# A change to a kernel

A Trainium2 kernel in raw Bass. Each change is traced through the code before it is run; then its result is given, and at the end why.

## The inputs

From the reference program:

~~~python
kernel_name = 'mk_gnn_preln_d1_gnn_r8_49c34e'
_drawn_inputs = setup_inputs
def setup_inputs(seed: int=0):
    np.random.seed(seed)
    _w = jnp.asarray
    def _rec_inputs():
        import jax
        import jax.numpy as jnp
        _gk = jax.random.key(seed)
        x = -0.000202 + 1 * jax.random.normal(jax.random.fold_in(_gk, 1), (12500, 128), jnp.float32)
        _s = jax.random.randint(jax.random.fold_in(_gk, 2), (200000,), 0, 12500, jnp.int32)
        _d = jax.random.randint(jax.random.fold_in(_gk, 3), (200000,), 0, 12500, jnp.int32)
        _loop = jnp.arange(12500, dtype=jnp.int32)
        src = jnp.concatenate([_s, _d, _loop])
        dst = jnp.concatenate([_d, _s, _loop])
        _o = jnp.argsort(dst, stable=True)
        src = src[_o]
        dst = dst[_o]
        edge_attr_64 = 0.000155561 + 1.00019 * jax.random.normal(jax.random.fold_in(_gk, 11), (412500, 64), jnp.float32)
        return (x, src, dst, edge_attr_64)
    x, src, dst, edge_attr_64 = _rec_inputs()
    def _L0_gnn_setup():
        import jax, jax.numpy as jnp
        import numpy as np
        N_NODES, N_EDGES = (6250, 75000)
        NODE_DIM, EDGE_DIM = (128, 64)
        H, HD = (4, 32)
        key = jax.random.key(seed)
        k = jax.random.split(key, 6)
        node_features = jax.random.normal(k[0], (N_NODES, NODE_DIM), jnp.float32)
        edge_indices = jax.random.randint(k[1], (2, N_EDGES), 0, N_NODES, jnp.int32)
        edge_features = jax.random.normal(k[2], (N_EDGES, EDGE_DIM), jnp.float32)
        W_node = jax.random.normal(k[3], (H * HD, NODE_DIM), jnp.float32) / np.sqrt(NODE_DIM).astype(np.float32)
        W_edge = jax.random.normal(k[4], (H * HD, EDGE_DIM), jnp.float32) / np.sqrt(EDGE_DIM).astype(np.float32)
        a = jax.random.normal(k[5], (H, 3 * HD), jnp.float32)
        return {'node_features': node_features, 'edge_indices': edge_indices, 'edge_features': edge_features, 'W_node': W_node, 'W_edge': W_edge, 'a': a}
    _L0_gnn_all = _L0_gnn_setup()
    _L0_gnn_in = {k: v for k, v in _L0_gnn_all.items() if k in ('W_node', 'W_edge', 'a')}
    del _L0_gnn_all
    return {'x': x, 'src': src, 'dst': dst, 'edge_attr_64': edge_attr_64, 'L0_gnn_W_node': _L0_gnn_in['W_node'], 'L0_gnn_W_edge': _L0_gnn_in['W_edge'], 'L0_gnn_a': _L0_gnn_in['a']}
def setup_inputs(seed=0):
    import zlib
    import numpy as np
    out = dict(_drawn_inputs(seed))
    spreads = {}
    factors = {}
    for name, (base, spread) in spreads.items():
        noise = np.random.default_rng([zlib.crc32(name.encode()), seed]).standard_normal(out[name].shape)
        drawn = base * np.exp(spread * noise) if base else spread * noise
        out[name] = jnp.asarray(drawn.astype(out[name].dtype))
    for name, factor in factors.items():
        out[name] = (out[name] * factor).astype(out[name].dtype)
    return out
~~~

## The kernel

This version passes the check below. Parts that the changes do not touch are left out, as marked.

~~~python
import concourse.bass as bass
from concourse import mybir
from contextlib import ExitStack
P = 128
N = 12500
E = 412500
D = 128
H = 4
HD = 32
K = 64
W = 98
NP = P * W
T = 3224
KB = 13
BLOCKS = T // KB
PAIRS2 = BLOCKS // 2
SLOTS = 4
HB = HD + 1
VAL = H * HB
ROW = VAL + H
COL = KB + 1
CL = 512
CE = P * T // CL
SENTINEL = 16000
BIG = 2.0 ** 126
EPS = 1e-5
NG = 7
STEPS = W // NG
UN = 8
ITERS = BLOCKS // UN
RING = 8
PIECES = 8
PT = T // PIECES
def graph_attention_kernel(nc, x, x_t, src, dstf, dst16, lasts, ends, first, ea, w_node, w_node_t, a_blk, we2,
                           ident_c, centre_c, cols_c, out):
    fp32, bf16, i32, i16 = mybir.dt.float32, mybir.dt.bfloat16, mybir.dt.int32, mybir.dt.int16
    ALU = mybir.AluOpType
    ACT = mybir.ActivationFunctionType
    ds = bass.ds
    rows = nc.dram_tensor("rows_scratch", [NP, ROW], fp32).ap()
    tnode_d = nc.dram_tensor("tnode_scratch", [NP, H], fp32).ap()
    rest_d = nc.dram_tensor("rest_scratch", [NP, 1], fp32).ap()
    tdst_d = nc.dram_tensor("tdst_scratch", [P * T + NP, H], fp32).ap()
    state_d = nc.dram_tensor("state_scratch", [P * T + 1, ROW], fp32).ap()
    ctx = ExitStack()
    with ctx:
        def sb(name, shape, dt):
            return ctx.enter_context(nc.sbuf_tensor(name, shape, dt))
        def ps(name, cols):
            return ctx.enter_context(nc.psum_tensor(name, [P, cols], fp32))
        def sem(name):
            return ctx.enter_context(nc.semaphore(name))
        big = sb("big", [P, T * H], fp32)
        td = big[:, :].rearrange("p (t h) -> p t h", h=H)
        hT = big[:, 0:NP]
        xr = big[:, 0:NP].rearrange("p (w d) -> p w d", d=D)
        idx = sb("idx", [P, 2, SLOTS * KB], i32)
        slots = sb("slots", [P, SLOTS * KB, ROW], fp32)
        V = sb("V", [P, 2, ROW * COL], fp32)
        R = sb("R", [P, 2, KB, ROW], fp32)
        eab = sb("eab", [P, 2, KB * P], fp32)
        pen = sb("pen", [P, BLOCKS, H, COL], bf16)
        pen_a = sb("pen_a", [P, T], bf16)
        att = sb("att", [P, H * COL], fp32)
        z = sb("z", [P, H * KB], fp32)
        z2 = sb("z2", [P, H * KB], fp32)
        dm = sb("dm", [P, H * KB], fp32)
# ... lines 68 to 76 left out
        cols = sb("cols", [P, W + 4], fp32)
        last_b = sb("last_b", [P, CL], fp32)
        half_n = sb("half_n", [P, W + 1], fp32)
        sgn = sb("sgn", [P, W + 1], fp32)
        chunk_i = sb("chunk_i", [P, W + 1], i32)
        within = sb("within", [P, W + 1], fp32)
        cnt = sb("cnt", [P, W + 1], fp32)
        deg = sb("deg", [P, W], fp32)
        none_f = sb("none_f", [P, W], fp32)
        pick = sb("pick", [P, W], fp32)
        put_i = sb("put_i", [P, W], i32)
        get_i = sb("get_i", [P, W], i32)
        rest = sb("rest", [P, W], fp32)
        tnode = sb("tnode", [P, W, H], fp32)
# ... lines 91 to 96 left out
        ends_s = sb("ends_s", [P, 4], fp32)
        first_i = sb("first_i", [P, 1], i32)
        t_first = sb("t_first", [P, H], fp32)
        x_first = sb("x_first", [P, D], fp32)
        rest_first = sb("rest_first", [P, 1], fp32)
        s_first = sb("s_first", [P, ROW], fp32)
        flag = sb("flag", [P, 8], fp32)
        fe_i = sb("fe_i", [P, 1], i32)
        fix_i = sb("fix_i", [P, 1], i32)
        assert UN % (2 * SLOTS) == 0 and BLOCKS % UN == 0 and T % PIECES == 0
        slot_flat = slots[:, :, :].rearrange("p a b -> p (a b)")
        sq = [slot_flat[:, k * NG * P:(k + 1) * NG * P] for k in range(2)]
        row_t = [slot_flat[:, 2 * NG * P + k * NG * ROW:2 * NG * P + (k + 1) * NG * ROW].rearrange("p (w r) -> p w r", r=ROW)
# ... lines 110 to 114 left out
        junk = pen[:, :, :, :].rearrange("p a b c -> p (a b c)")
        junk_a = [junk[:, k * CL:(k + 1) * CL] for k in range(9)]
        junk_v = [junk[:, 9 * CL + k * CE:9 * CL + (k + 1) * CE] for k in range(RING)]
        junk_w = V[:, 1, :].bitcast(bf16)[:, 0:T]
        A = ps("A", 2048)
# ... lines 120 to 126 left out
        WE = D + 2 * H
        proj = [(0, 3, ps_ae[0]), (3, 6, ps_ae[1]), (6, 7, ps_w)]
        loaded_x = [sem(f"loaded_x{k}") for k in range(STEPS)]
        loaded_w, loaded_ends, loaded_dst, loaded_lasts = (
            sem("loaded_w"), sem("loaded_ends"), sem("loaded_dst"), sem("loaded_lasts"))
        filled, tdst_filled, zeroed, zero_stored = sem("filled"), sem("tdst_filled"), sem("zeroed"), sem("zero_stored")
        half_done, w_done, w_copied, consts = sem("half_done"), sem("w_done"), sem("w_copied"), sem("consts")
        centre_done, squared, var_done, var_copied, std_done, projected, rows_ready = (
            sem("centre_done"), sem("squared"), sem("var_done"), sem("var_copied"), sem("std_done"),
            sem("projected"), sem("rows_ready"))
        rows_stored = [sem(f"rows_stored{k}") for k in range(2)]
        chunk_ready, chunk_dma, chunk_used = sem("chunk_ready"), [sem(f"chunk_dma{k}") for k in range(RING)], sem("chunk_used")
        put_ready, tnode_stored, scattered, rest_ready, rest_stored = (
            sem("put_ready"), sem("tnode_stored"), sem("scattered"), sem("rest_ready"), sem("rest_stored"))
        pen_a_done, pen_set, pen_done, first_dma, flags_done = (
            sem("pen_a_done"), sem("pen_set"), sem("pen_done"), sem("first_dma"), sem("flags_done"))
        td_dma = [sem(f"td_dma{k}") for k in range(PIECES)]
        idx_dma = [sem(f"idx_dma{k}") for k in range(2)]
        ea_dma = [sem(f"ea_dma{k}") for k in range(2)]
        gather_dma = [sem(f"gather_dma{k}") for k in range(SLOTS)]
        store_dma = [sem(f"store_dma{k}") for k in range(2)]
        ae_done, logits_done, d_ready, w_ready, a_ready, val_done, scanned, copied = (
            sem("ae_done"), sem("logits_done"), sem("d_ready"), sem("w_ready"), sem("a_ready"), sem("val_done"),
            sem("scanned"), sem("copied"))
        end_packed, end_t, mf_done, fac_done, sf_done, end_back, fix_gather, fix_max, fix_exp, fix_ready, fix_dma = (
            sem("end_packed"), sem("end_t"), sem("mf_done"), sem("fac_done"), sem("sf_done"), sem("end_back"),
            sem("fix_gather"), sem("fix_max"), sem("fix_exp"), sem("fix_ready"), sem("fix_dma"))
        get_dma = [sem(f"get_dma{k}") for k in range(STEPS)]
        slots_taken = sem("slots_taken")
        em_done, group_done, stored = sem("em_done"), sem("group_done"), sem("stored")
        x_again = [sem(f"x_again{k}") for k in range(STEPS // 2)]
        block = ctx.enter_context(nc.Block())
        def after(eng, s, v):
            if not (isinstance(v, int) and v <= 0):
                eng.wait_ge(s, v)
        def loop(eng, body):
            for q in range(UN):
                body(0, q)
            with eng.Fori(1, ITERS) as it:
                for q in range(UN):
                    body(it, q)
        EB = ITERS * UN
        hk = lambda a: a.rearrange("p (h t) -> p h t", h=H)
        vcols = lambda k: V[:, k, :].rearrange("p (c t) -> p c t", t=COL)
        mcols = lambda k: V[:, k, VAL * COL:ROW * COL]
        def tail_views():
            f = {}
            o = 0
            def take(n, parts=P):
                nonlocal o
                a = v_tail[0:parts, o:o + n]
                o += n
                return a
            f["pk"], f["pm"] = take(VAL), take(VAL)
            f["pw"], f["mk"] = take(P), take(P)
# ... lines 182 to 186 left out
            def more(n, parts=P):
                nonlocal q
                a = r0[0:parts, q:q + n]
                q += n
                return a
            f["mf4"], f["g1"], f["g2"], f["sf4"] = more(P + 1, H), more(P, H), more(P, H), more(P + 1, H)
            f["cf"] = more(ROW)
# ... lines 194 to 198 left out
            assert q <= KB * ROW
            return f
        @block.sync
        def _(sp):
            sp.dma_start(last_b[:, :], lasts.broadcast_to([P, CL])).then_inc(loaded_lasts, 16)
            sp.dma_start(cols[:, :], cols_c).then_inc(loaded_lasts, 16)
            for a, b in ((w_raw, w_node), (we_raw, we2), (a_sb, a_blk), (centre, centre_c), (ident, ident_c)):
                sp.dma_start(a[:, :], b).then_inc(loaded_w, 16)
            sp.dma_start(w_ext[:, 0:D], w_node_t).then_inc(loaded_w, 16)
            for g in range(STEPS):
                sp.dma_start(hT[:, g * NG * P:(g + 1) * NG * P], x_t[:, g * NG * P:(g + 1) * NG * P]).then_inc(loaded_x[g], 16)
            sp.dma_start(dst_s, dstf).then_inc(loaded_dst, 16)
            sp.dma_start(ends_s[:, :], ends).then_inc(loaded_ends, 16)
            sp.dma_start(first_i[:, :], first).then_inc(loaded_ends, 16)
            sp.wait_ge(zeroed, 1)
            sp.dma_start(state_d[P * T:P * T + 1, :], zero_row[:, :]).then_inc(zero_stored, 16)
            td_rows = tdst_d[0:P * T, :].rearrange("(p t) h -> p (t h)", p=P)
            sp.dma_start(idx[:, 0, :], src[:, 0:SLOTS * KB]).then_inc(idx_dma[0], 16)
            sp.wait_ge(filled, 1)
            for k in range(H):
                sp.wait_ge(centre_done, 8 + k)
                sp.dma_start(td_rows[:, k * T:(k + 1) * T], fill).then_inc(tdst_filled, 16)
            for g in range(STEPS):
                sp.wait_ge(rows_ready, g + 1)
                sp.dma_start(rows.rearrange("(p w) r -> p w r", p=P)[:, g * NG:(g + 1) * NG, :], row_t[g % 2]).then_inc(rows_stored[g % 2], 16)
                if g == 6:
                    sp.wait_ge(tdst_filled, 64)
                    for d in range(2):
                        sp.dma_start(eab[:, d, :], ea[d * P:(d + 1) * P, :]).then_inc(ea_dma[d], 16)
            sp.dma_start(tnode_d.rearrange("(p w) h -> p (w h)", p=P), tnode[:, :, :].rearrange("p w h -> p (w h)")).then_inc(tnode_stored, 16)
            sp.wait_ge(rest_ready, 1)
            sp.dma_start(rest_d.rearrange("(p w) a -> p (w a)", p=P), rest[:, :]).then_inc(rest_stored, 16)
            sp.wait_ge(scattered, 16 * W)
            for k in range(PIECES):
                a, b = k * PT * H, (k + 1) * PT * H
                sp.dma_start(big[:, a:b], td_rows[:, a:b]).then_inc(td_dma[k], 16)
            state_rows = state_d[0:P * T, :].rearrange("(p t) r -> p (t r)", p=P)
            def store(b, k):
                sp.wait_ge(copied, b + 1)
                sp.dma_start(state_rows[:, ds(b * (KB * ROW), KB * ROW)], R[:, k, :, :].rearrange("p t r -> p (t r)")).then_inc(store_dma[k], 16)
            def body(it, q):
                i = it * UN + q
                if q % SLOTS == 0:
                    j = it * 2 + q // SLOTS
                    after(sp, gather_dma[SLOTS - 1], j * (16 * KB))
                    sp.dma_start(idx[:, 1 - q // SLOTS, :], src[:, ds(j * (SLOTS * KB) + SLOTS * KB, SLOTS * KB)]).then_inc(idx_dma[1 - q // SLOTS], 16)
                if q % 2 == 0:
                    d = it * (UN // 2) + q // 2
                    sp.wait_ge(ae_done, d + 1)
                    sp.dma_start(eab[:, q // 2 % 2, :], ea[ds(d * P + 2 * P, P), :]).then_inc(ea_dma[q // 2 % 2], 16)
                if not (isinstance(i, int) and i == 0):
                    store(i - 1, 1 - q % 2)
            loop(sp, body)
            store(EB - 1, 1)
            sp.wait_ge(d_ready, EB)
            for m in range(STEPS // 2):
                a, b = m * 2 * NG, (m + 1) * 2 * NG
                sp.dma_start(xr[:, a:b, :], x.rearrange("(p w) d -> p w d", p=P)[:, a:b, :]).then_inc(x_again[m], 16)
            o = out[0:NP, :].rearrange("(p w) d -> p w d", p=P)
            for g in range(STEPS):
                sp.wait_ge(group_done, g + 1)
                sp.dma_start(o[:, g * NG:(g + 1) * NG, :], xr[:, g * NG:(g + 1) * NG, :]).then_inc(stored, 16)
            sp.wait_ge(stored, 16 * STEPS)
            sp.wait_ge(fix_dma, 16)
        @block.gpsimd
        def _(pool):
            def gather(buf, table, index, done):
                pool.indirect_dma_start(buf, None, table, bass.IndirectOffsetOnAxis(ap=index, axis=0)).then_inc(done, 16)
            def scatter(table, index, buf, done):
                pool.indirect_dma_start(table, bass.IndirectOffsetOnAxis(ap=index, axis=0), buf, None).then_inc(done, 16)
            nc.gpsimd.memset(minus_half[:, :], -0.5)
            pool.drain()
            pool.wait_ge(loaded_lasts, 32)
            nc.gpsimd.tensor_tensor(half_n[:, :], cols[:, 0:W + 1], minus_half[:, 0:1].broadcast_to([P, W + 1]), ALU.add).then_inc(half_done, 1)
            for k in range(W + 1):
                if k % 9 == 0:
                    pool.wait_ge(chunk_ready, k // 9 + 1)
                if k >= RING:
                    pool.wait_ge(chunk_used, k - RING + 1)
                gather(ring[:, k % RING, :], dst16[:, :], chunk_i[:, k:k + 1], chunk_dma[k % RING])
            pool.wait_ge(tdst_filled, 64)
            pool.wait_ge(put_ready, 1)
            for g in range(STEPS):
                pool.wait_ge(rows_ready, g + 1)
                for n in range(NG):
# ... lines 284 to 287 left out
            gather(t_first[:, :], tnode_d[:, :], first_i[:, 0:1], first_dma)
            for k in range(2):
                pool.wait_ge(rows_stored[k], 16 * (STEPS // 2))
            def body(it, q):
                s = q % SLOTS
                if s == 0:
                    pool.wait_ge(idx_dma[q // SLOTS], it * 16 + 16)
                after(pool, val_done, it * UN + q - SLOTS + 1)
                pool.sem_inc(slots_taken, 1)
                for j in range(KB):
                    gather(slots[:, s * KB + j, :], rows[:, :], idx[:, q // SLOTS, s * KB + j:s * KB + j + 1], gather_dma[s])
            loop(pool, body)
            pool.wait_ge(rest_stored, 16)
            gather(x_first[:, :], x[:, :], first_i[:, 0:1], first_dma)
            gather(rest_first[:, :], rest_d[:, :], first_i[:, 0:1], first_dma)
            pool.wait_ge(flags_done, 1)
            pool.wait_ge(zero_stored, 16)
            for k in range(2):
                pool.wait_ge(store_dma[k], 16 * (BLOCKS // 2))
            pool.wait_ge(val_done, BLOCKS)
            gather(s_first[:, :], state_d[:, :], fe_i[:, 0:1], fix_gather)
            for g in range(STEPS):
                if g >= 7:
                    pool.wait_ge(group_done, g - 6)
                for n in range(NG):
                    k = g * NG + n
                    gather(slots[:, k % 49, :], state_d[:, :], get_i[:, k:k + 1], get_dma[g])
            pool.wait_ge(fix_ready, 1)
            pool.wait_ge(stored, 16 * STEPS)
            scatter(out[:, :], fix_i[:, 0:1], x_first[:, :], fix_dma)
        @block.scalar
        def _(act):
            act.wait_ge(half_done, 1)
            act.wait_ge(loaded_lasts, 32)
            def count_chunks(m):
                for k in range(9 * m, 9 * m + 9):
                    nc.scalar.activation(junk_a[k % 9], last_b[:, :], ACT.Sign, bias=half_n[:, k:k + 1], scale=-1.0, accum_out=sgn[:, k:k + 1])
                act.drain()
                nc.scalar.activation(chunk_i[:, 9 * m:9 * m + 9], sgn[:, 9 * m:9 * m + 9], ACT.Copy, bias=CL / 2.0, scale=0.5).then_inc(chunk_ready, 1)
            def copy_weights():
                act.wait_ge(w_done, 1)
                act.wait_ge(consts, 1)
                nc.scalar.copy(w_ext[:, D:D + 2 * H], ps_x[:, 128:128 + 2 * H])
                nc.scalar.copy(w_att[0:K, 0:H], ps_x[0:K, 256:256 + H])
                nc.scalar.copy(w_att[K:2 * K, H:2 * H], ps_x[K:2 * K, 256:256 + H]).then_inc(w_copied, 1)
            def node_step(g):
                act.wait_ge(centre_done, g + 1)
                after(act, var_done, g - 1)
                nc.scalar.activation(sq[g % 2], centred[g % 2], ACT.Square)
                nc.scalar.activation(hT[:, g * NG * P:(g + 1) * NG * P], centred[g % 2], ACT.Relu).then_inc(squared, 1)
            def deviation(part):
                a, b = part * W // 2, (part + 1) * W // 2
                act.wait_ge(var_copied, part + 1)
                nc.scalar.activation(std[:, a:b], var_s[:, a:b], ACT.Sqrt).then_inc(std_done, 1)
            count_chunks(0)
            copy_weights()
            for g in range(STEPS):
                node_step(g)
                if g < 10:
                    count_chunks(g + 1)
            deviation(0)
            deviation(1)
            act.wait_ge(pen_a_done, 1)
            act.wait_ge(pen_set, 1)
            for h in range(H):
                last = nc.scalar.activation(pen[:, :, h, 1:COL], pen_a[:, :].rearrange("p (b t) -> p b t", t=KB), ACT.Relu)
            last.then_inc(pen_done, 1)
            def body(it, q):
                i = it * UN + q
                v = q % 2
                act.wait_ge(d_ready, i + 1)
                after(act, val_done, i - 1)
                nc.scalar.activation(w_exp[v], D1[:, v, :], ACT.Exp).then_inc(w_ready, 1)
                after(act, scanned, i)
                nc.scalar.activation(a_all.rearrange("p (h v t) -> p h v t", h=H, v=HB),
                                     D2[:, v, :].rearrange("p (h a t) -> p h a t", h=H, a=1).broadcast_to([P, H, HB, COL]),
                                     ACT.Exp).then_inc(a_ready, 1)
                if not (isinstance(i, int) and i == 0):
                    copy_state(i - 1, 1 - v, it, q)
            def copy_state(b, k, it, q):
                if isinstance(b, int):
                    after(act, store_dma[k], 16 * (b // 2))
                else:
                    after(act, store_dma[k], it * (8 * UN) + 16 * ((q - 1) // 2))
                nc.scalar.copy(R[:, k, :, :], vcols(k)[:, :, 1:COL].rearrange("p c t -> p t c")).then_inc(copied, 1)
            loop(act, body)
            act.wait_ge(scanned, EB)
            copy_state(EB - 1, 1, 0, 0)
            act.wait_ge(mf_done, 1)
            f = tail_views()
            nc.scalar.activation(f["e1"], f["e1"], ACT.Exp)
            nc.scalar.activation(f["e2"], f["e2"], ACT.Exp)
            nc.scalar.activation(f["g1"], f["g1"], ACT.Exp)
            nc.scalar.activation(f["g2"], f["g2"], ACT.Exp).then_inc(fac_done, 1)
            act.wait_ge(fix_max, 1)
            nc.scalar.activation(f["fx"], f["fx"], ACT.Exp).then_inc(fix_exp, 1)
            for g in range(STEPS):
                act.wait_ge(get_dma[g], 16 * NG)
                after(act, group_done, g - 1)
                k = g * NG % 49
                nc.scalar.activation(f["em"][g % 2], slots[:, k:k + NG, VAL:ROW], ACT.Exp, scale=-1.0).then_inc(em_done, 1)
        @block.vector
        def _(dve):
# ... lines 391 to 398 left out
            dve.drain().then_inc(filled, 1)
            dve.sem_inc(zeroed, 1)
            dve.sem_inc(consts, 1)
            def count_within(k):
                dve.wait_ge(chunk_dma[k % RING], 16 * (k // RING + 1))
                nc.vector.tensor_scalar(junk_v[k % RING], ring[:, k % RING, :], cols[:, k:k + 1], None, ALU.is_lt, ALU.add,
                                        accum_out=within[:, k:k + 1]).then_inc(chunk_used, 1)
            def variance(part):
                a, b = part * W // 2, (part + 1) * W // 2
                dve.wait_ge(var_done, 7 * (part + 1))
                nc.vector.tensor_scalar(var_s[:, a:b], var_p[part], 1.0 / D, EPS, ALU.mult, ALU.add).then_inc(var_copied, 1)
            def project_copy(g):
                dve.wait_ge(projected, g + 1)
                after(dve, rows_stored[g % 2], 16 * (g // 2))
                for a, b, bank in proj:
                    v = bank[:, 0:(b - a) * WE].rearrange("p (w r) -> p w r", r=WE)
# ... lines 415 to 468 left out
            dve.drain()
            for g in range(STEPS):
                project_copy(g)
            nc.vector.memset(pen[:, :, :, 0:1], -BIG).then_inc(pen_set, 1)
# ... lines 473 to 490 left out
            def targets(k):
                dve.wait_ge(td_dma[k], 16)
                a, b = k * PT, (k + 1) * PT
                if k == 0:
                    dve.wait_ge(first_dma, 16)
                    nc.vector.tensor_copy(td[:, 0, :], t_first[:, :])
                    dve.drain()
                for h in range(H):
                    nc.vector.tensor_tensor_scan(td[:, a:b, h], pen_a[:, a:b], td[:, a:b, h],
                                                 td[:, a - 1, h:h + 1] if k else -BIG, ALU.min, ALU.max)
            def logits(it, q):
                i = it * UN + q
                v = q % 2
                s = q % SLOTS
                dve.wait_ge(gather_dma[s], it * (32 * KB) + 16 * KB * (q // SLOTS + 1))
                nc.vector.tensor_tensor(hk(z[:, :]), slots[:, s * KB:(s + 1) * KB, VAL:ROW].rearrange("p t h -> p h t"),
                                        td[:, ds(i * KB, KB), :].rearrange("p t h -> p h t"), ALU.add)
                dve.drain()
                if v == 0:
                    dve.wait_ge(ae_done, it * (UN // 2) + q // 2 + 1)
                nc.vector.tensor_tensor(hk(z2[:, :]), hk(z[:, :]),
                                        ps_ae[q // 2 % 2][:, v * H * KB:(v + 1) * H * KB].rearrange("p (t h) -> p h t", h=H),
                                        ALU.add).then_inc(logits_done, 1)
                dve.drain()
                nc.vector.scalar_tensor_tensor(hk(att[:, :])[:, :, 1:COL], hk(z2[:, :]), 0.2, hk(z2[:, :]), ALU.mult, ALU.max)
                dve.drain()
                after(dve, copied, i - 1)
                nc.vector.tensor_tensor_scan(mcols(v), pen[:, ds(i, 1), :, :].rearrange("p a h t -> p (a h t)"), att[:, :], 0.0, ALU.min, ALU.max)
                dve.drain()
                after(dve, a_ready, i - 1)
                nc.vector.tensor_tensor(hk(D1[:, v, :]), hk(att[:, :])[:, :, 1:COL], hk(mcols(v))[:, :, 1:COL], ALU.subtract)
                nc.vector.tensor_tensor(hk(dm[:, :]), hk(mcols(v))[:, :, 0:KB], hk(mcols(v))[:, :, 1:COL], ALU.subtract)
                nc.vector.tensor_copy(hk(att[:, :])[:, :, 0:1], hk(mcols(v))[:, :, KB:COL])
                dve.drain()
                nc.vector.scalar_tensor_tensor(hk(D2[:, v, :])[:, :, 1:COL], pen[:, ds(i, 1), :, 1:COL].rearrange("p a h t -> p (a h) t"),
                                               -BIG, hk(dm[:, :]), ALU.add, ALU.add)
                dve.drain().then_inc(d_ready, 1)
            def sums(b, k, s, fresh):
                dve.wait_ge(w_ready, b + 1)
                v4 = vcols(k)[:, 0:VAL, :].rearrange("p (h v) t -> p h v t", h=H)
                nc.vector.tensor_tensor(v4[:, :, :, 1:COL],
                                        slots[:, s * KB:(s + 1) * KB, 0:VAL].rearrange("p t (h v) -> p h v t", h=H),
                                        w_exp[k].rearrange("p (h a t) -> p h a t", h=H, a=1).broadcast_to([P, H, HB, KB]),
                                        ALU.mult).then_inc(val_done, 1)
                if fresh:
                    nc.vector.memset(vcols(k)[:, 0:VAL, 0:1], 0.0)
                else:
                    nc.vector.tensor_copy(vcols(k)[:, 0:VAL, 0:1], vcols(1 - k)[:, 0:VAL, KB:COL])
                dve.drain()
                dve.wait_ge(a_ready, b + 1)
                nc.vector.tensor_tensor_scan(V[:, k, 0:VAL * COL], a_all, V[:, k, 0:VAL * COL], 0.0, ALU.mult, ALU.add).then_inc(scanned, 1)
            dve.wait_ge(pen_done, 1)
            targets(0)
            dve.drain()
            def body(it, q):
                first_block = isinstance(it, int) and q == 0
                logits(it, q)
                if isinstance(it, int) and q < PIECES - 1:
                    targets(q + 1)
                if not first_block:
                    sums(it * UN + q - 1, 1 - q % 2, (q - 1) % SLOTS, isinstance(it, int) and q == 1)
            loop(dve, body)
            dve.drain()
            sums(EB - 1, 1, SLOTS - 1, False)
            dve.drain()
            f = tail_views()
            endc = vcols(1)[:, :, KB:COL].rearrange("p c a -> p (c a)")
            hv = lambda a: a.rearrange("p (h v) -> p h v", h=H)
            wide = lambda a, n: a.rearrange("p (h b) -> p h b", b=1).broadcast_to([P, H, n])
            dve.wait_ge(copied, EB - 1)
            nc.vector.tensor_copy(hv(f["pk"][:, 0:D]), hv(endc[:, 0:VAL])[:, :, 0:HD])
            nc.vector.tensor_copy(f["pk"][:, D:VAL].rearrange("p (h b) -> p h b", b=1), hv(endc[:, 0:VAL])[:, :, HD:HB])
            nc.vector.tensor_copy(hv(f["pm"][:, 0:D]), wide(endc[:, VAL:ROW], HD))
            nc.vector.tensor_copy(f["pm"][:, D:VAL], endc[:, VAL:ROW])
            nc.vector.tensor_copy(f["pw"], flag[:, 3:4].broadcast_to([P, P]))
            dve.wait_ge(store_dma[0], 16 * (BLOCKS // 2))
            nc.vector.memset(f["mf"], 0.0)
            nc.vector.memset(f["mf4"], 0.0)
# ... lines 569 to 575 left out
            dve.drain()
            nc.vector.tensor_tensor_scan(f["mf"][:, 1:P + 1], f["mk"], pm_t, 0.0, ALU.min, ALU.max)
            nc.vector.tensor_tensor_scan(f["mf4"][:, 1:P + 1], f["mk"][0:H, :], pm4, 0.0, ALU.min, ALU.max)
            dve.drain()
            nc.vector.tensor_tensor(f["e1"], f["mf"][:, 0:P], f["mf"][:, 1:P + 1], ALU.subtract)
# ... lines 581 to 645 left out
        def _(pe):
# ... lines 647 to 651 left out
            def centring(g):
                pe.wait_ge(loaded_x[g], 16)
                after(pe, squared, g - 1)
                for a, b in ((0, 512), (512, NG * P)):
                    last = mm(centred[g % 2][:, a:b], centre[:, :], hT[:, g * NG * P + a:g * NG * P + b], start=True, stop=True)
                last.then_inc(centre_done, 1)
            centring(0)
            pe.wait_ge(w_copied, 1)
            for g in range(STEPS):
                if g + 1 < STEPS:
                    centring(g + 1)
                pe.wait_ge(squared, g + 1)
# ... lines 664 to 666 left out
            pe.wait_ge(var_copied, 2)
            for g in range(STEPS):
                after(pe, rows_ready, g)
                for a, b, bank in proj:
                    for n in range(a, b):
                        last = mm(bank[:, (n - a) * WE:(n - a + 1) * WE], hT[:, (g * NG + n) * P:(g * NG + n + 1) * P], w_ext[:, :],
                                  start=True, stop=True)
                last.then_inc(projected, 1)
            pe.wait_ge(rows_ready, STEPS)
            def body(it, q):
                if q % 2 == 0:
                    k = q // 2 % 2
                    pe.wait_ge(ea_dma[k], it * 32 + 16 * (q // 4 + 1))
                    after(pe, logits_done, it * UN + q - 2)
                    for n in range(KB):
                        last = mm(ps_ae[k][:, n * 2 * H:(n + 1) * 2 * H], eab[:, k, n * P:(n + 1) * P], w_att[:, :], start=True, stop=True)
                    last.then_inc(ae_done, 1)
            loop(pe, body)
            f = tail_views()
            pe.wait_ge(end_packed, 1)
# ... lines 687 to 695 left out
def kernel(**inputs):
    import numpy as _np
    import concourse.bacc as _bacc
    from concourse import mybir as _mybir
    from concourse.bass_utils import run_bass_kernel_spmd as _run
    x = _np.asarray(inputs["x"])
    src = _np.asarray(inputs["src"])
    dst = _np.asarray(inputs["dst"])
    ea = _np.asarray(inputs["edge_attr_64"])
    w_node = _np.asarray(inputs["L0_gnn_W_node"])
    w_edge = _np.asarray(inputs["L0_gnn_W_edge"])
    att = _np.asarray(inputs["L0_gnn_a"])
    f4 = _np.float32
    xp = _np.zeros((NP, D), f4)
    xp[:N] = x
    xt = xp.reshape(P, W, D).transpose(2, 1, 0).reshape(D, NP)
    srcp = _np.zeros(P * T, _np.int32)
    srcp[:E] = src
    dstp = _np.full(P * T, SENTINEL, _np.int32)
    dstp[:E] = dst
    dst2 = dstp.reshape(P, T)
    dst512 = dstp.reshape(CL, CE)
    ends = _np.full((P, 4), -1.0, f4)
    ends[1:, 0] = dst2[:-1, -1]
    ends[:, 1] = dst2[:, 0]
    ends[:, 2] = dst2[:, -1]
    ends[:-1, 3] = dst2[1:, 0]
    eap = _np.zeros((P * T, K), f4)
    eap[:E] = ea
    eat = eap.reshape(P, PAIRS2, KB, 2, K).transpose(1, 3, 4, 2, 0).reshape(PAIRS2 * P, KB * P)
    eat = _np.concatenate([eat, _np.zeros((2 * P, KB * P), f4)])
    a_blk = _np.zeros((P, 3 * H), f4)
    for h in range(H):
        for k in range(3):
            a_blk[h * HD:(h + 1) * HD, k * H + h] = att[h, k * HD:(k + 1) * HD]
    cols = _np.zeros((P, W + 4), f4)
    cols[:, :W + 1] = _np.arange(P)[:, None] * W + _np.arange(W + 1)[None, :]
    cols[:, W + 1] = _np.arange(P) * T
    cols[:, W + 2] = NP + _np.arange(P)
    given = {
        "x": xp, "x_t": xt, "src": _np.concatenate([srcp.reshape(P, T), _np.zeros((P, SLOTS * KB), _np.int32)], axis=1), "dstf": dst2.astype(f4), "dst16": dst512.astype(_np.int16),
        "lasts": dst512[:, -1].astype(f4).reshape(1, CL), "ends": ends, "first": dst2[:, 0:1], "ea": eat,
        "w_node": w_node, "w_node_t": w_node.T, "a_blk": a_blk, "we2": _np.concatenate([w_edge, w_edge], axis=1),
        "ident": _np.eye(P, dtype=f4), "centre": (_np.eye(P) - 1.0 / P).astype(f4), "cols": cols,
    }
    nc = _bacc.Bacc("TRN2", target_bir_lowering=False, num_devices=1)
    arrays, args = {}, []
    for name, a in given.items():
        a = _np.ascontiguousarray(a)
        arrays[f"in_{name}_dram"] = a
        args.append(nc.dram_tensor(f"in_{name}_dram", a.shape, _mybir.dt.from_np(a.dtype), kind="ExternalInput").ap())
    args.append(nc.dram_tensor("out_0_dram", (NP + P, D), _mybir.dt.float32, kind="ExternalOutput").ap())
    graph_attention_kernel(nc, *args)
    r = _run(nc, [arrays], core_ids=[0])
    return r.results[0]["out_0_dram"][:N]
~~~

## The check

Each version is built for the chip and then run in the instruction-level simulator with its race detector on. The run must end, and the outputs must be finite and agree with the reference within bounds. A version can fail by a data race, a semaphore race, a deadlock, NaN or inf, wrong values, a read of memory that it has not written, or a refusal by the build. The simulator fills memory that was never written with NaN and refuses most reads of bytes that still belong to an earlier tile. The race detector takes semaphore waits and drains, with what follows from them, as order. Queue order serves between TensorE's matmuls and transposes, except in the row-tile case below; on another engine it does not order a compute instruction's write after an earlier compute instruction's read, whatever the distance. It also counts as data races, when nothing orders them, two engines on one PSUM bank and 32-partition quadrant, reads included; two matmuls from different row tiles of one tiling mode into one bank and quadrant; and two Pool instructions in which different Q7 cores both read or both write the same 16 partitions, the cores being counted from each operand's start partition. A wait on an engine's compute instruction covers its earlier compute instructions. Most reads of SBUF or PSUM bytes last written under another tensor's name are refused, padding included.

## Change 1, to the kernel above

~~~diff
--- before.py
+++ after.py
@@ -29,9 +29,11 @@
 UN = 8
 ITERS = BLOCKS // UN
 RING = 8
+SINGLES = (3, 7)
+SINGLE_JOBS = {0: [(0, 0, 25, 19)], 1: [(0, 44, 25, 19)], 2: [(0, 88, 23, 17)], 4: [(1, 0, 25, 19)], 5: [(1, 44, 25, 19)], 6: [(1, 88, 23, 17)]}
 PIECES = 8
 PT = T // PIECES
-def graph_attention_kernel(nc, x, x_t, src, dstf, dst16, lasts, ends, first, ea, w_node, w_node_t, a_blk, we2,
+def graph_attention_kernel(nc, x, x_t, src, dstf, dst16, lasts, ends, first, single, ea, w_node, w_node_t, a_blk, we2,
                            ident_c, centre_c, cols_c, out):
     fp32, bf16, i32, i16 = mybir.dt.float32, mybir.dt.bfloat16, mybir.dt.int32, mybir.dt.int16
     ALU = mybir.AluOpType
@@ -55,6 +57,7 @@
         hT = big[:, 0:NP]
         xr = big[:, 0:NP].rearrange("p (w d) -> p w d", d=D)
         idx = sb("idx", [P, 2, SLOTS * KB], i32)
+        sidx = sb("sidx", [1, len(SINGLES), P], i32)
         slots = sb("slots", [P, SLOTS * KB, ROW], fp32)
         V = sb("V", [P, 2, ROW * COL], fp32)
         R = sb("R", [P, 2, KB, ROW], fp32)
@@ -144,6 +147,10 @@
         idx_dma = [sem(f"idx_dma{k}") for k in range(2)]
         ea_dma = [sem(f"ea_dma{k}") for k in range(2)]
         gather_dma = [sem(f"gather_dma{k}") for k in range(SLOTS)]
+        sidx_dma = [sem(f"sidx_dma{k}") for k in range(len(SINGLES))]
+        row_dma = {(k, m, e): sem(f"row_dma_{e}{k}_{m}") for k, jobs in SINGLE_JOBS.items() for m, _, _, _ in jobs
+                   for e in ("sp", "act")}
+        sidx_taken, single_turn = sem("sidx_taken"), sem("single_turn")
         store_dma = [sem(f"store_dma{k}") for k in range(2)]
         ae_done, logits_done, d_ready, w_ready, a_ready, val_done, scanned, copied = (
             sem("ae_done"), sem("logits_done"), sem("d_ready"), sem("w_ready"), sem("a_ready"), sem("val_done"),
@@ -159,12 +166,40 @@
         def after(eng, s, v):
             if not (isinstance(v, int) and v <= 0):
                 eng.wait_ge(s, v)
+        def by_single(i):
+            return (i % UN in SINGLES or (i and i + UN in [a + i - i % UN for a in SINGLES])) and i > 0
+        def pool_steps(i):
+            return KB - 1 if by_single(i) else KB
+        def gathered(it, q):
+            s = q % SLOTS
+            lap = sum(pool_steps(UN + b) for b in range(UN) if b % SLOTS == s)
+            done = sum(pool_steps(b) for b in range(q + 1) if b % SLOTS == s)
+            if isinstance(it, int) and it == 0:
+                return 16 * done
+            one = sum(pool_steps(UN + b) for b in range(q + 1) if b % SLOTS == s)
+            zero = sum(pool_steps(b) for b in range(UN) if b % SLOTS == s)
+            return it * (16 * lap) + 16 * (zero + one - lap)
+        def single_rows(eng, m, p0, n, done):
+            slot = SINGLES[m] % SLOTS
+            for a in range(p0, p0 + n, 16):
+                b = min(a + 16, p0 + n)
+                _, at = nc.values_load_multi_w_load_instructions(
+                    sidx[0:1, m, a:b], engines=(eng.engine,), min_val=0, max_val=NP - 1,
+                    skip_runtime_bounds_check_because="node numbers of the input")
+                for j in range(b - a):
+                    eng.dma_start(slots[a + j:a + j + 1, slot * KB + KB - 1, :], rows[ds(at[j], 1), :]).then_inc(done, 16)
+        def late(it, m, q):
+            return isinstance(it, int) and (it + (1 if SINGLES[m] <= q else 0)) * UN + SINGLES[m] >= EB
+        def single_lap(it, m, q):
+            return it + (1 if SINGLES[m] <= q else 0)
         def loop(eng, body):
             for q in range(UN):
                 body(0, q)
-            with eng.Fori(1, ITERS) as it:
+            with eng.Fori(1, ITERS - 1) as it:
                 for q in range(UN):
                     body(it, q)
+            for q in range(UN):
+                body(ITERS - 1, q)
         EB = ITERS * UN
         hk = lambda a: a.rearrange("p (h t) -> p h t", h=H)
         vcols = lambda k: V[:, k, :].rearrange("p (c t) -> p c t", t=COL)
@@ -214,6 +249,8 @@
             sp.dma_start(state_d[P * T:P * T + 1, :], zero_row[:, :]).then_inc(zero_stored, 16)
             td_rows = tdst_d[0:P * T, :].rearrange("(p t) h -> p (t h)", p=P)
             sp.dma_start(idx[:, 0, :], src[:, 0:SLOTS * KB]).then_inc(idx_dma[0], 16)
+            for m in range(len(SINGLES)):
+                sp.dma_start(sidx[:, m, :], single[:, m * P:(m + 1) * P]).then_inc(sidx_dma[m], 16)
             sp.wait_ge(filled, 1)
             for k in range(H):
                 sp.wait_ge(centre_done, 8 + k)
@@ -232,6 +269,15 @@
             for k in range(PIECES):
                 a, b = k * PT * H, (k + 1) * PT * H
                 sp.dma_start(big[:, a:b], td_rows[:, a:b]).then_inc(td_dma[k], 16)
+            for k in range(2):
+                sp.wait_ge(rows_stored[k], 16 * (STEPS // 2))
+            for m in range(len(SINGLES)):
+                sp.wait_ge(sidx_dma[m], 16)
+            sp.sem_inc(single_turn, 1)
+            for q in range(UN):
+                for m, p0, n, _ in SINGLE_JOBS.get(q, ()):
+                    if SINGLES[m] <= q:
+                        single_rows(sp, m, p0, n, row_dma[q, m, "sp"])
             state_rows = state_d[0:P * T, :].rearrange("(p t) r -> p (t r)", p=P)
             def store(b, k):
                 sp.wait_ge(copied, b + 1)
@@ -240,7 +286,10 @@
                 i = it * UN + q
                 if q % SLOTS == 0:
                     j = it * 2 + q // SLOTS
-                    after(sp, gather_dma[SLOTS - 1], j * (16 * KB))
+                    if q:
+                        sp.wait_ge(gather_dma[SLOTS - 1], gathered(it, SLOTS - 1))
+                    elif not (isinstance(it, int) and it == 0):
+                        sp.wait_ge(gather_dma[SLOTS - 1], gathered(it - 1, UN - 1))
                     sp.dma_start(idx[:, 1 - q // SLOTS, :], src[:, ds(j * (SLOTS * KB) + SLOTS * KB, SLOTS * KB)]).then_inc(idx_dma[1 - q // SLOTS], 16)
                 if q % 2 == 0:
                     d = it * (UN // 2) + q // 2
@@ -248,6 +297,19 @@
                     sp.dma_start(eab[:, q // 2 % 2, :], ea[ds(d * P + 2 * P, P), :]).then_inc(ea_dma[q // 2 % 2], 16)
                 if not (isinstance(i, int) and i == 0):
                     store(i - 1, 1 - q % 2)
+                for m, p0, n, _ in SINGLE_JOBS.get(q, ()):
+                    if not late(it, m, q):
+                        lap = single_lap(it, m, q)
+                        sp.wait_ge(sidx_dma[m], lap * 16 + 16)
+                        after(sp, val_done, lap * UN + SINGLES[m] - SLOTS + 1)
+                        sp.sem_inc(single_turn, 1)
+                        single_rows(sp, m, p0, n, row_dma[q, m, "sp"])
+                for m, a in enumerate(SINGLES):
+                    if q == a % UN:
+                        lap = it + 1 if a < UN else it
+                        if not (isinstance(it, int) and (lap * UN + a >= EB or lap == 0)):
+                            after(sp, sidx_taken, lap * len(SINGLES) - len(SINGLES) + m + 1)
+                            sp.dma_start(sidx[:, m, :], single[:, ds(lap * (len(SINGLES) * P) + m * P, P)]).then_inc(sidx_dma[m], 16)
             loop(sp, body)
             store(EB - 1, 1)
             sp.wait_ge(d_ready, EB)
@@ -294,7 +356,8 @@
                     pool.wait_ge(idx_dma[q // SLOTS], it * 16 + 16)
                 after(pool, val_done, it * UN + q - SLOTS + 1)
                 pool.sem_inc(slots_taken, 1)
-                for j in range(KB):
+                i = it * UN + q
+                for j in range(pool_steps(i if isinstance(i, int) else UN + q)):
                     gather(slots[:, s * KB + j, :], rows[:, :], idx[:, q // SLOTS, s * KB + j:s * KB + j + 1], gather_dma[s])
             loop(pool, body)
             pool.wait_ge(rest_stored, 16)
@@ -364,12 +427,30 @@
                                      ACT.Exp).then_inc(a_ready, 1)
                 if not (isinstance(i, int) and i == 0):
                     copy_state(i - 1, 1 - v, it, q)
+                for m, p0, n_sp, n in SINGLE_JOBS.get(q, ()):
+                    if not late(it, m, q):
+                        lap = single_lap(it, m, q)
+                        act.wait_ge(sidx_dma[m], lap * 16 + 16)
+                        after(act, val_done, lap * UN + SINGLES[m] - SLOTS + 1)
+                        act.sem_inc(single_turn, 1)
+                        single_rows(act, m, p0 + n_sp, n, row_dma[q, m, "act"])
+                        if p0 + n_sp + n == P:
+                            act.sem_inc(sidx_taken, 1)
             def copy_state(b, k, it, q):
                 if isinstance(b, int):
                     after(act, store_dma[k], 16 * (b // 2))
                 else:
                     after(act, store_dma[k], it * (8 * UN) + 16 * ((q - 1) // 2))
                 nc.scalar.copy(R[:, k, :, :], vcols(k)[:, :, 1:COL].rearrange("p c t -> p t c")).then_inc(copied, 1)
+            for k in range(2):
+                act.wait_ge(rows_stored[k], 16 * (STEPS // 2))
+            for m in range(len(SINGLES)):
+                act.wait_ge(sidx_dma[m], 16)
+            act.sem_inc(single_turn, 1)
+            for q in range(UN):
+                for m, p0, n_sp, n in SINGLE_JOBS.get(q, ()):
+                    if SINGLES[m] <= q:
+                        single_rows(act, m, p0 + n_sp, n, row_dma[q, m, "act"])
             loop(act, body)
             act.wait_ge(scanned, EB)
             copy_state(EB - 1, 1, 0, 0)
@@ -502,7 +583,14 @@
                 i = it * UN + q
                 v = q % 2
                 s = q % SLOTS
-                dve.wait_ge(gather_dma[s], it * (32 * KB) + 16 * KB * (q // SLOTS + 1))
+                dve.wait_ge(gather_dma[s], gathered(it, q))
+                if by_single(i if isinstance(i, int) else UN + q):
+                    for k, jobs in SINGLE_JOBS.items():
+                        for m, _, n_sp, n_act in jobs:
+                            if SINGLES[m] % UN == q:
+                                lap = it if SINGLES[m] < UN else it - 1
+                                dve.wait_ge(row_dma[k, m, "sp"], lap * (16 * n_sp) + 16 * n_sp)
+                                dve.wait_ge(row_dma[k, m, "act"], lap * (16 * n_act) + 16 * n_act)
                 nc.vector.tensor_tensor(hk(z[:, :]), slots[:, s * KB:(s + 1) * KB, VAL:ROW].rearrange("p t h -> p h t"),
                                         td[:, ds(i * KB, KB), :].rearrange("p t h -> p h t"), ALU.add)
                 dve.drain()
@@ -543,12 +631,12 @@
             targets(0)
             dve.drain()
             def body(it, q):
-                first_block = isinstance(it, int) and q == 0
+                first_block = isinstance(it, int) and it == 0 and q == 0
                 logits(it, q)
-                if isinstance(it, int) and q < PIECES - 1:
+                if isinstance(it, int) and it == 0 and q < PIECES - 1:
                     targets(q + 1)
                 if not first_block:
-                    sums(it * UN + q - 1, 1 - q % 2, (q - 1) % SLOTS, isinstance(it, int) and q == 1)
+                    sums(it * UN + q - 1, 1 - q % 2, (q - 1) % SLOTS, isinstance(it, int) and it == 0 and q == 1)
             loop(dve, body)
             dve.drain()
             sums(EB - 1, 1, SLOTS - 1, False)
@@ -720,6 +808,13 @@
     ends[:, 1] = dst2[:, 0]
     ends[:, 2] = dst2[:, -1]
     ends[:-1, 3] = dst2[1:, 0]
+    last_step = srcp.reshape(P, BLOCKS, KB)[:, :, KB - 1]
+    single = _np.zeros((ITERS + 1, len(SINGLES), P), _np.int32)
+    for it in range(ITERS):
+        for m, a in enumerate(SINGLES):
+            if it * UN + a < BLOCKS:
+                single[it, m] = last_step[:, it * UN + a]
+    single = single.reshape(1, -1)
     eap = _np.zeros((P * T, K), f4)
     eap[:E] = ea
     eat = eap.reshape(P, PAIRS2, KB, 2, K).transpose(1, 3, 4, 2, 0).reshape(PAIRS2 * P, KB * P)
@@ -734,7 +829,7 @@
     cols[:, W + 2] = NP + _np.arange(P)
     given = {
         "x": xp, "x_t": xt, "src": _np.concatenate([srcp.reshape(P, T), _np.zeros((P, SLOTS * KB), _np.int32)], axis=1), "dstf": dst2.astype(f4), "dst16": dst512.astype(_np.int16),
-        "lasts": dst512[:, -1].astype(f4).reshape(1, CL), "ends": ends, "first": dst2[:, 0:1], "ea": eat,
+        "lasts": dst512[:, -1].astype(f4).reshape(1, CL), "ends": ends, "first": dst2[:, 0:1], "single": single, "ea": eat,
         "w_node": w_node, "w_node_t": w_node.T, "a_blk": a_blk, "we2": _np.concatenate([w_edge, w_edge], axis=1),
         "ident": _np.eye(P, dtype=f4), "centre": (_np.eye(P) - 1.0 / P).astype(f4), "cols": cols,
     }
~~~

### Trace

1. Hunks in order.
 - Constants: `SINGLES = (3, 7)`, `SINGLE_JOBS` for q = 0, 1, 2 (m=0) and 4, 5, 6 (m=1); new argument `single`.
 - New tile `sidx` [1, 2, 128] i32.
 - New semaphores: 2 `sidx_dma`, 12 `row_dma`, `sidx_taken`, `single_turn`.
 - Helpers `by_single`, `pool_steps`, `gathered`, `single_rows`, `late`, `single_lap`. `loop` peels the last lap.
 - SP: loads `sidx`, waits `rows_stored`, issues row DMAs, reloads `sidx`, has new waits on `gather_dma[3]`.
 - Pool: `pool_steps` gathers per block.
 - ACT: row DMAs and `sidx_taken`.
 - DVE: new gather and row waits, guards with `it == 0`.
 - Host: array `single`.

2. Constants: BLOCKS = 248, ITERS = 31, EB = 248, ROW = 136, STEPS = 14. In `by_single` the second clause needs a = 8 + i % 8, which neither 3 nor 7 meets. Single blocks are thus exactly those with i % 8 in {3, 7}, block 3 of lap 0 included. Pool gathers 12 columns for them and 13 for the others.

3. Does `gathered` match Pool's counts? Slot 3: blocks 3 and 7 give 12 each, lap = 24. (0,3) gives 192, (0,7) gives 384. At it = 1, q = 3: 384 + 16·(24+12−24) = 576, which is 36 gathers. At it = 30, q = 7: 11520 + 384 = 11904 = 31·24·16. Slot 0: lap 26; it = 1, q = 0 gives 416 + 16·(26+13−26) = 624 = 39·16. SP at q = 0 uses `gathered(it - 1, UN - 1)`: it = 1 gives 384, both blocks of lap 0. All agree.

4. Do the row jobs cover all partitions? m=0: SP 0–24, ACT 25–43; SP 44–68, ACT 69–87; SP 88–110, ACT 111–127. m=1 is the same. The counts 25/19, 25/19, 23/17 are the ones DVE multiplies by 16. The destination is `slots[a + j:a + j + 1, slot * KB + KB - 1, :]`, slot 3, column 51, exactly the column Pool skips. Source and destination are [1,136] fp32, with no cast, legal from SP and ACT. Full coverage closes the unwritten-read question for column 51.

5. Which lap does a job serve? `SINGLES[m] <= q` is false for 3 against 0, 1, 2 and for 7 against 4, 5, 6. So `single_lap` = it, the prologue loops issue nothing, and `late` at it = 30 tests 243 and 247 against 248: never late. Thirty-one laps of each job are issued; DVE's last wait is 30·400 + 400 = 12400 = 31·25·16. No lap is missing.

6. Slot reuse: `after(sp, val_done, lap * UN + SINGLES[m] - SLOTS + 1)` is 8·lap for m=0 and 8·lap+4 for m=1. Block 8·lap−1 last used slot 3, and its `sums` raises `val_done` to 8·lap. Block 8·lap+3 raises it to 8·lap+4. Its `logits` read is earlier on DVE and covered by the same increment. ACT has the same wait. Write after read is ordered.

7. First use in lap 0: `val_done` is skipped there. `slots` also holds `sq` and `row_t`. Both engines wait `rows_stored[k]` ≥ 112 each, so all 14 stores have landed, ordering the reads of `row_t` and the DRAM reads of `rows`. `sq` occupies elements 0–1791 and `row_t` ends at 3696, while column 51 starts at 6936. Lines 110 to 114 are left out and may name other views. ACT has also waited `pen_set`, raised on DVE after all of `project_copy`; SP has waited `scattered`. No printed access conflicts.

8. Could one semaphore be met by a later lap's increments? `row_dma` of lap L+1 is issued only after `val_done` 8(L+1) or 8(L+1)+4. Is that after DVE's wait for lap L? Yes: the `logits` with that wait precedes the `sums` raising the count. Each wait needs the full total, which meets the Trainium skill's rule, in the DMA page, that only the full count means the data has landed.

9. `sidx` reload, m=0 at q = 3: threshold `lap * len(SINGLES) - len(SINGLES) + m + 1` with lap = it+1 is 2·it+1. ACT increments at q = 2 and q = 6, where 111+17 = 128 = P, giving 2·it+1 and 2·it+2. It matches, and ACT's loads precede its increment.
 Are SP's own loads ordered before the DMA overwrites `sidx`? `store(i - 1)` at q = 3 waits `copied` ≥ 8it+3. ACT's copy there follows its `d_ready` ≥ 8it+4 wait, and DVE gives that only after waiting every `row_dma` of block 8it+3. Those DMAs take their addresses from SP's loads, so the loads are ordered. For m=1, q = 7 and `copied` 8it+7 behave alike. The following wait on `sidx_dma` is 16·lap+16, with one load per lap. Lap 31 is never loaded because 31·8+3 ≥ 248.

10. Deadlock? For block 3, SP finishes its rows at q = 2 after `store(1)` (`copied` ≥ 2). ACT's q = 2 needs `d_ready` 3 and `scanned` 2, both from DVE body 2. DVE waits for block 3's rows only in body 3. In a middle lap, `copied` ≥ 8L already implies `val_done` 8L, so the new `val_done` wait adds nothing. Block 7: ACT's q = 6 needs `d_ready` 8L+7 and `scanned` 8L+6, given in DVE body 6. The reload at q = 3 needs `sidx_taken` from ACT's q = 2. There is no cycle. Before the loops, SP itself has issued the row stores ACT waits for.

11. Peeled lap: `Fori(1, ITERS - 1)` runs 1 to 29, then integer 30. The guards on `targets`, `first_block` and `fresh` now test `it == 0`. `copy_state` at b = 239 waits 16·119; the register form at it = 30, q = 0 gives 1920 − 16 = 1904, equal. `src` at j = 61 ends at 3276, the padded width. `ea` at d = 123 ends at 126·128, its padded height.

12. Values: `single[it, m]` is step 12 of block 8it+a per partition, the index Pool used to take from column 12 of that block. Reload offset `lap * 256 + m * 128` matches the layout (32, 2, 128). The argument order agrees with the dict: `single` stands after `first`.

13. Resources: the listed semaphores come to about 117 + 16 = 133 of the 256 on the core, of which some are reserved. `sidx` adds 1 KiB per partition; the printed large tiles sum to near 170 KB of about 208 KiB, hidden ones aside. `single_turn` is never waited on, so it cannot race. `single_rows` takes at most 16 values a call; whether the builder accepts this with its registers cannot be read from the code.

14. Tail: Pool waits `val_done` BLOCKS before reusing `slots`, and DVE has by then waited for all row DMAs. Its gathers use columns 0–48.

15. Weighing: no fault is found. The riskiest new access is the reload of `sidx` after SP's register loads, closed by `sp.wait_ge(copied, b + 1)` inside `store` together with the `sidx_taken` wait. The remaining doubt is the register-load builder call and the left-out slot views. The forecast is a pass.

Verdict before the run: it passes the check (chance of passing: 77 in 100).

### Result

The version passed the check. It also gave the right result on a Trainium2 chip.

## Why change 1 passed

A near version deadlocked:

~~~text
DeadlockException: Deadlock detected!
simulate(): machine quiescent with 8 timeline(s) still parked — deadlock:
  Core 0: ACT waits for DVE, DVE waits for ACT.
  The program has branches, so an instruction said to be still to come may never run.
  Core 0: ACT is stuck at I-7552 (Activation, kernel.py:425): scanned (Sem195) is 239 and must be >= 240. DVE I-9600 (TensorScalarPtr, kernel.py:629) would add 1, but comes 15 instructions after I-9581, where DVE is stuck; 7 more instructions would add to it.
[cut]
~~~

From that version to this one:

~~~diff
--- before.py
+++ after.py
@@ -632,10 +632,10 @@
             dve.drain()
             def body(it, q):
-                first_block = isinstance(it, int) and q == 0
+                first_block = isinstance(it, int) and it == 0 and q == 0
                 logits(it, q)
-                if isinstance(it, int) and q < PIECES - 1:
+                if isinstance(it, int) and it == 0 and q < PIECES - 1:
                     targets(q + 1)
                 if not first_block:
-                    sums(it * UN + q - 1, 1 - q % 2, (q - 1) % SLOTS, isinstance(it, int) and q == 1)
+                    sums(it * UN + q - 1, 1 - q % 2, (q - 1) % SLOTS, isinstance(it, int) and it == 0 and q == 1)
             loop(dve, body)
             dve.drain()
~~~

The fragile place is the peeled last lap. `loop` now also calls `body(ITERS - 1, q)` with the Python integer 30, so `isinstance(it, int)` no longer means lap 0. The passing `first_block = isinstance(it, int) and it == 0 and q == 0` keeps the pipelined `sums(239)` at block 240.

In the near version `first_block` is true again at it = 30, q = 0. Laps 0 to 29 have then run `sums` for blocks 0 to 238, so `scanned` is 239. ACT at block 240 gets its `d_ready` of 241, then executes `after(act, scanned, i)` and needs 240: the message's numbers. DVE goes on to `logits(30, 1)`, where `after(dve, copied, i - 1)` needs 240. `copied` stays at 239, because ACT's `copy_state(239)` follows its blocked wait. That wait is likely I-9581; the message does not name its semaphore. The remaining `sums` for blocks 240 to 247 make eight increments: I-9600 and the seven more.

The other guards prevent a second run of `targets(1)` to `targets(7)`, and zeroing the carry at block 240 through `fresh`. Their separate effect is not run.

The rule comes from the code: a test for "first lap" by type fails once a later lap is also traced with an integer. The message confirms it for `first_block`.

The trace in hindsight. Step 11 decided it: it noted that the last lap arrives as "integer 30" and that the three guards "now test `it == 0`". It did not follow what the old guards would do, and step 15 ranked the `sidx` reload as riskier. Step 7 rested partly on the left-out slot views, and step 13 on hidden tiles and the builder's register loads. The pass settles the build question, and it shows no reported conflict on column 51 or on the `sidx` reload; the chip run also gave the right result.

To carry over. When a loop is changed to peel its last lap with a Python integer, check every `isinstance(it, int)` guard in each engine's body, and count a pipelined stage's increments across the seam into that lap.
